# A change to a kernel

A Trainium2 kernel in raw Bass. Each change is traced through the code before it is run; then its result is given, and at the end why.

## The inputs

From the reference program:

~~~python
kernel_name = 'mk_gps_d1_gnn_r8_3eda02'
~~~

The reference program's inputs, by name, type and shape:

~~~text
x: float32 [6250, 256]
src: int32 [200000]
dst: int32 [200000]
L0_gnn_W: float32 [256, 256]
L0_gnn_att_src: float32 [8, 32]
L0_gnn_att_dst: float32 [8, 32]
L0_gnn_bias: float32 [256]
L0_mix_Wqkv: float32 [768, 256]
L0_mix_bqkv: float32 [768]
L0_mix_Wproj: float32 [256, 256]
L0_mix_bproj: float32 [256]
L0_mix_temperature: float32 [1, 8, 1, 1]
L0_ffn_gate_w: float32 [256, 16]
L0_ffn_gate_b: float32 [16]
L0_ffn_w1: float32 [16, 256, 512]
L0_ffn_b1: float32 [16, 512]
L0_ffn_w2: float32 [16, 512, 256]
L0_ffn_b2: float32 [16, 256]
L0_ffn_gamma: float32 [256]
L0_ffn_beta: float32 [256]
~~~

## The kernel

This version passes the check below. Parts that the changes do not touch are left out, as marked.

~~~python
from contextlib import ExitStack
import concourse.bass as bass
from concourse import mybir
F32 = mybir.dt.float32
BF16 = mybir.dt.bfloat16
I32 = mybir.dt.int32
U32 = mybir.dt.uint32
ALU = mybir.AluOpType
ACT = mybir.ActivationFunctionType
AXX = mybir.AxisListType.X
RMAX = bass.bass_isa.ReduceOp.max
P = 128
# ... lines 13 to 15 left out
H = 8
C = D // H
T = 50
# ... lines 19 to 21 left out
TILES_PER_CHUNK = 4
CHUNK = TILES_PER_CHUNK * P
CHUNKS = 392
STEPS = CHUNKS + BLOCKS - 1
ROW = D + H
V1 = C + 1
DIAGS = C // 2 + 1
HALF = H // 2
FEAT = (DIAGS - 1) * C
FCH = FEAT // P
WRAP = C + DIAGS - 1
# ... lines 33 to 44 left out
SCALE = float(C) ** 0.25
SLOPE = 0.2
PAD_DST = 1 << 20
R = 4
# ... lines 49 to 59 left out
assert CHUNKS * CHUNK >= E and CHUNKS == OCT * (T - 1)
def wait(eng, sem, value):
    if isinstance(value, int) and value <= 0:
        return
    eng.wait_ge(sem, value)
# ... lines 65 to 82 left out
    dve.tensor_tensor(m, st[:, :, 1], st[:, :, 4], ALU.subtract)
    dve.tensor_tensor(st[:, :, 0], st[:, :, 2], st[:, :, 5], ALU.add)
    dve.drain()
    dve.tensor_tensor(v, m, m, ALU.mult)
    dve.drain()
    dve.tensor_scalar(v, v, 0.25, None, ALU.mult)
    dve.tensor_tensor(m, st[:, :, 1], st[:, :, 4], ALU.add)
    dve.drain()
    dve.scalar_tensor_tensor(out=v, in0=st[:, :, 0], scalar=1.0 / D, in1=v, op0=ALU.mult, op1=ALU.add)
    dve.tensor_scalar(m, m, 0.5, None, ALU.mult)
    dve.drain()
def bcast_rows(ap, n):
    return ap.unsqueeze(0).broadcast_to([P, n])
def gps_layer(nc, x, src, dst, gnn_W, att_src, att_dst, gnn_bias, Wqkv, bqkv, Wproj, bproj, temperature,
              gate_w, gate_b, w1, b1, w2, b2, gamma, beta, out):
    top = ExitStack()
    def sb(name, shape, dt=F32, ctx=None):
        return (ctx or top).enter_context(nc.sbuf_tensor(name, shape, dt))
    def ps(name, shape, ctx):
        return ctx.enter_context(nc.psum_tensor(name, shape, F32))
    def sem(name, ctx=None):
        return (ctx or top).enter_context(nc.semaphore(name))
    with top:
        node_rows = nc.dram_tensor("node_rows", (T * P, ROW), F32).ap()
        qn_dram = nc.dram_tensor("qn_dram", (TQ * P, D), F32).ap()
        src_pad = nc.dram_tensor("src_pad", (CHUNKS, CHUNK), I32).ap()
        dst_pad = nc.dram_tensor("dst_pad", (CHUNKS, CHUNK), I32).ap()
        dst_bc = nc.dram_tensor("dst_bc", (4 * P, CHUNK), BF16).ap()
        slot_x = nc.dram_tensor("slot_x", ((SPARE + 1) * SLOT_ROWS, D), F32).ap()
        slot_y = nc.dram_tensor("slot_y", (SLOT_TILES * SLOT_ROWS, D), F32).ap()
        b1_cols = nc.dram_tensor("b1_cols", (NEXP, P, FF // P), F32).ap()
        resid = sb("resid", [P, T, D])
# ... lines 115 to 120 stand in the diff
        ident_bf = sb("ident_bf", [P, P], BF16)
        adm_parts = sb("adm_parts", [P, T, 3, 2 * H], BF16)
        b_gnn = sb("b_gnn", [P, D])
        acc = sb("acc", [P, T, ROW])
        early = ExitStack()
        wp_t = sb("wp_t", [P, 2, D], ctx=early)
        b_proj = sb("b_proj", [P, D], ctx=early)
        mix_w = sb("mix_w", [P, FCH, H, C], ctx=early)
        w_far = sb("w_far", [P, 2, P], ctx=early)
        w_lin = sb("w_lin", [P, 2, P], ctx=early)
        w_gram = sb("w_gram", [P, 2, P], ctx=early)
        k_col = sb("k_col", [P, 2], ctx=early)
        v_col = sb("v_col", [P, 2], ctx=early)
        c_col = sb("c_col", [P, 1], ctx=early)
        sel_sum = sb("sel_sum", [P, FEAT], ctx=early)
        sel_far = sb("sel_far", [P, P], ctx=early)
        head_ones = sb("head_ones", [P, P], ctx=early)
        W_Q = D + 2 * H
        HT = FEAT // 2
        GK = HT + 1
# ... lines 141 to 149 stand in the diff
        b_qkv = sb("b_qkv", [P, 3 * D], ctx=setup)
        ss_scale = sb("ss_scale", [P, 2 * H], ctx=setup)
        nrm_scale = sb("nrm_scale", [P, 2 * H], ctx=setup)
        mv = sb("mv", [P, T, 2], ctx=setup)
        rstd = sb("rstd", [P, T], ctx=setup)
        nmr = sb("nmr", [P, T], ctx=setup)
        a_s = sb("a_s", [P, T, H], ctx=setup)
        meet = sb("meet", [P, FCH + 1, C], ctx=setup)
        tg_sb = [sb(f"tg_sb{i}", [P, GK + P + 1], ctx=setup) for i in range(2)]
        with ExitStack() as c:
            raw = sb("raw", [P, 6, D], ctx=c)
            raw_w = sb("raw_w", [P, 2, D], ctx=c)
            raw_p = sb("raw_p", [P, 2, D], ctx=c)
            gw_t = sb("gw_t", [P, 2, D], ctx=c)
            att_bd = sb("att_bd", [P, 2, 2 * H], ctx=c)
            zrow = sb("zrow", [P, D], ctx=c)
            temp_b = sb("temp_b", [P, H], ctx=c)
            pad_i = sb("pad_i", [P, CHUNK], I32, ctx=c)
            pad_s = sb("pad_s", [P, CHUNK], I32, ctx=c)
            iota_i = sb("iota_i", [P, P], I32, ctx=c)
            iota_ci = sb("iota_ci", [P, 1], I32, ctx=c)
            b1_raw = sb("b1_raw", [NEXP * FF // P, P], ctx=c)
            b1_t = sb("b1_t", [P, NEXP * FF // P], ctx=c)
            st6 = sb("st6", [P, T, 6], ctx=c)
            once = sb("once", [P, 2 * C], ctx=c)
            p_meet = ps("s1_pmeet", [P, 512], c)
            pt = [ps(f"s1_pt{i}", [P, 512], c) for i in range(2)]
            pw = ps("s1_pw", [P, 512], c)
            x_zeroed = sem("x_zeroed", c)
            x_in = [sem(f"x_in{i}", c) for i in range(4)]
            x_rest_in = sem("x_rest_in", c)
            w_in = sem("w_in", c)
# ... lines 182 to 206 left out
            def _(sp):
# ... lines 208 to 219 left out
                for h in range(H):
                    p0 = (h % 4) * C
                    for k, a in enumerate((att_src, att_dst)):
                        sp.dma_start(att_bd[p0:p0 + C, h // 4, k * H + h:k * H + h + 1],
# ... lines 224 to 227 left out
                for lst, pad, pads in ((src, src_pad, pad_s), (dst, dst_pad, pad_i)):
# ... lines 229 to 231 left out
                    sp.dma_start(pad[full + 1:CHUNKS, :], pads[0:CHUNKS - full - 1, :]).then_inc(scratch_out, 16)
                sp.dma_start(slot_x[SPARE * SLOT_ROWS:(SPARE + 1) * SLOT_ROWS, :].rearrange("(t p) f -> p t f", p=P),
                             zrow[:].unsqueeze(1).broadcast_to([P, SLOT_ROWS // P, D])).then_inc(scratch_out, 16)
                for t in range(T, TQ):
                    sp.dma_start(qn_dram[t * P:(t + 1) * P, :], zrow[:]).then_inc(scratch_out, 16)
                sp.wait_ge(scratch_out, (9 + TQ - T) * 16)
                sp.wait_ge(copied, len(turns) + 1)
                sp.dma_start(b1_cols.rearrange("e p c -> p e c"), b1_t[:].rearrange("p (e c) -> p e c", e=NEXP)).then_inc(b1_out, 16)
                sp.wait_ge(b1_out, 16)
            @block.gpsimd
            def _(pool):
                pool.memset(ident[:], 0.0)
                pool.memset(ones[:], 1.0)
                pool.memset(valid[:], 1.0)
                pool.iota(iota_i[:], [[1, P]], base=0, channel_multiplier=0)
                pool.iota(iota_ci[:], [[1, 1]], base=0, channel_multiplier=1).then_inc(iotas, 1)
                pool.drain()
                pool.affine_select(out=ident[:], in_=ident[:], compare_op=ALU.not_equal, fill=1.0, base=0,
                                   pattern=[[-1, P]], channel_multiplier=1).then_inc(ident_ready, 1)
                pool.affine_select(out=valid[:], in_=valid[:], compare_op=ALU.is_ge, fill=0.0, base=N - 1,
                                   pattern=[[-P, T]], channel_multiplier=-1)
                for ap, vec, n in ((b_qkv, bqkv, 3 * D), (b_proj, bproj, D), (b_gnn, gnn_bias, D)):
                    pool.dma_start(ap[:], bcast_rows(vec, n)).then_inc(b_in, 16)
                pool.dma_start(temp_b[:], bcast_rows(temperature.rearrange("a h b c -> (a h b c)"), H)).then_inc(b_in, 16)
            @block.vector
            def _(dve):
                dve.memset(resid[:, NFULL:T, :], 0.0).then_inc(x_zeroed, 1)
                dve.memset(att_bd[:], 0.0).then_inc(att_zeroed, 1)
                dve.memset(pad_s[:], 0).then_inc(pads_set, 1)
                dve.memset(pad_i[:], PAD_DST).then_inc(pads_set, 1)
                dve.memset(zrow[:], 0.0).then_inc(pads_set, 1)
                dve.memset(ss_scale[:, 0:H], SCALE * SCALE)
                dve.memset(ss_scale[:, H:2 * H], 1.0)
                dve.memset(nrm_scale[:, H:2 * H], SCALE)
                dve.wait_ge(iotas, 1)
# ... lines 267 to 272 stand in the diff
                    dve.tensor_reduce(once[:, half * C:(half + 1) * C], ident[:].rearrange("p (j i) -> p i j", i=C), AXX, ALU.add)
                dve.memset(head_ones[:], 0.0)
                dve.memset(c_col[:], SCALE ** 4 * C_COEF)
                dve.drain()
                for j in range(HALF):
                    dve.memset(head_ones[j * C:(j + 1) * C, j * C:(j + 1) * C], 1.0)
                base = once[:, 0:1]
                dve.tensor_tensor(sel_sum[:].rearrange("p (d i) -> p d i", i=C), once[:, 0:C].unsqueeze(1).broadcast_to([P, DIAGS - 1, C]),
                                  bass.AP(base.tensor, base.offset, [[base.ap[0][0], P], [1, DIAGS - 1], [1, C]]), ALU.add).then_inc(sel_built, 1)
                id4 = ident[:].rearrange("p (j a b) -> p j a b", j=HALF, a=2)
                far4 = sel_far[:].rearrange("p (j a b) -> p j a b", j=HALF, a=2)
                for a in range(2):
                    dve.tensor_tensor(far4[:, :, a, :], id4[:, :, 0, :], id4[:, :, 1, :], ALU.add)
                dve.tensor_tensor(meet[:, FCH, :], once[:, 0:C], once[:, DIAGS - 1:DIAGS - 1 + C], ALU.add)
                for t in range(T):
                    if t % (NFULL // 4) == 0 and t < NFULL:
                        dve.wait_ge(x_in[t // (NFULL // 4)], 16)
                    if t == NFULL:
                        dve.wait_ge(x_rest_in, 16)
                    dve.bn_stats(st6[:, t, :], resid[:, t, :])
                dve.drain()
                moments(dve, mv, st6)
                dve.tensor_scalar(rstd[:], mv[:, :, 1], LN_EPS, None, ALU.add).then_inc(var_ready, 1)
                dve.wait_ge(std_ready, 1)
                dve.reciprocal(rstd[:], rstd[:])
                dve.drain()
                dve.scalar_tensor_tensor(out=nmr[:], in0=mv[:, :, 0], scalar=-1.0, in1=rstd[:], op0=ALU.mult, op1=ALU.mult)
                dve.wait_ge(b_in, 4 * 16)
                dve.tensor_scalar(nrm_scale[:, 0:H], temp_b[:], SCALE * SCALE, None, ALU.mult)
                dve.wait_ge(meet_turned, 1)
                dve.tensor_copy(meet[:, 0:FCH, :], p_meet[:, 0:FCH * C].rearrange("p (m i) -> p m i", i=C))
                dve.drain()
                dve.tensor_scalar(meet[0:C, 0, :], meet[0:C, 0, :], -0.5, None, ALU.mult)
            @block.tensor
            def _(pe):
                pe.wait_ge(ident_ready, 1)
                pe.wait_ge(sel_built, 1)
                for m in range(FCH):
                    mm = pe.transpose(p_meet[:, m * C:(m + 1) * C], sel_sum[0:C, m * P:(m + 1) * P], ident[0:C, 0:C])
# ... lines 312 to 339 left out
        def products(eng, feat, wrapped, u):
            base = wrapped[:, u, 0:1]
            whole = [base.ap[0][0], P]
            return eng.tensor_tensor(feat.rearrange("p (d i) -> p d i", i=C),
                                     bass.AP(base.tensor, base.offset, [whole, [0, DIAGS - 1], [1, C]]),
                                     bass.AP(base.tensor, base.offset, [whole, [1, DIAGS - 1], [1, C]]), ALU.mult)
        with ExitStack() as c:
# ... lines 347 to 374 left out
            ones_set = sem("ones_set", c)
# ... lines 376 to 398 left out
            def _(act):
                def normalise(t, s):
                    act.activation(xn[s][:], resid[:, bass.ds(t, 1), :].rearrange("p a f -> p (a f)"), ACT.Identity,
                                   bias=nmr[:, bass.ds(t, 1)], scale=rstd[:, bass.ds(t, 1)]).then_inc(xn_ready, 1)
                def take_xt(t, s):
                    act.wait_ge(xt_in_psum, t + 1)
                    wait(act, projected, t - 1)
                    act.copy(xt[s][:], p_t[:, 0:D].rearrange("p (a b) -> p a b", a=2)).then_inc(xt_ready, 1)
                def body(t, s):
                    act.wait_ge(projected, t + 1)
                    wait(act, row_out[s], (t - s) * 8)
# ... lines 410 to 413 left out
                    act.activation(sq[:], qk[s][:], ACT.Square).then_inc(squared, 1)
# ... lines 415 to 420 left out
                    wait(act, summed, t - 1)
                    act.activation(vm[s][:], v[s][:], ACT.Copy, scale=mask[s][:])
                    act.wait_ge(k_ready, t + 1)
                    act.activation(km[s][:].rearrange("p (h e) -> p h e", h=H), kk[s][:, :, 0:C], ACT.Copy,
                                   scale=mask[s][:]).then_inc(masked, 1)
# ... lines 426 to 436 left out
            def _(pe):
# ... lines 438 to 442 left out
                def turn(t, s):
                    pe.wait_ge(xn_ready, t + 1)
                    wait(pe, xt_ready, t)
                    pe.transpose(p_t[:, 0:P], xn[s][:, 0:P], ident[:])
                    pe.transpose(p_t[:, P:D], xn[s][:, P:D], ident[:]).then_inc(xt_in_psum, 1)
                def sums(t, s):
# ... lines 449 to 454 left out
                    for u in range(H):
                        mm = add_sum(p_main[u // 4][(u % 4) * C:(u % 4 + 1) * C, :], vm[s][:, u * C:(u + 1) * C], feat[s][:, u, :])
                    mm.then_inc(summed, 1)
                def body(t, s):
                    pe.wait_ge(xt_ready, t + 1)
                    wait(pe, row_ready, t)
                    wait(pe, qkv_taken, t)
# ... lines 462 to 481 left out
                for m in range(FCH):
                    pe.matmul(p_t[0:C, 0:H * C], meet[:, m, :], mix_w[:, m, :, :].rearrange("p h e -> p (h e)"), start=(m == 0), stop=False,
                              skip_group_check=True)
                for g in range(2):
                    mm = pe.matmul(p_t[0:C, g * P:(g + 1) * P], meet[:, FCH, :], w_far[:, g, :], start=False, stop=(g == 1), skip_group_check=True)
                mm.then_inc(met, 1)
            @block.vector
            def _(dve):
# ... lines 490 to 501 left out
                def body(t, s):
                    first = isinstance(t, int) and t == 0
                    dve.wait_ge(projected, t + 1)
                    wait(dve, masked, t - 1)
                    wait(dve, pool_feats, t - 1)
# ... lines 507 to 509 left out
                    if not first:
                        wait(dve, summed, t - 2)
                        features(t - 1, 1 - s, (0, 1))
                    dve.wait_ge(squared, t + 1)
                    dve.tensor_reduce(nrm[:], sq[:].rearrange("p (h e) -> p h e", e=C), AXX, ALU.add)
# ... lines 515 to 525 left out
                    dve.tensor_tensor(kk[s][:, :, 0:C], qk[s][:, D:2 * D].rearrange("p (h e) -> p h e", h=H),
                                      inv[s][:, H:2 * H].unsqueeze(2).broadcast_to([P, H, C]), ALU.mult)
# ... lines 528 to 530 left out
                    wait(dve, summed, t - 1)
                    dve.tensor_copy(k1[s][:, :, 0:P].rearrange("p g (j e) -> p g j e", e=C), kk[s][:, :, 0:C].rearrange("p (g j) e -> p g j e", g=2))
                    dve.tensor_copy(kk[s][:, :, C:WRAP], kk[s][:, :, 0:WRAP - C]).then_inc(k_ready, 1)
# ... lines 534 to 553 left out
                dve.tensor_scalar(mix_w[0:C, 0, :, :], p_t[0:C, 0:H * C].rearrange("p (h e) -> p h e", h=H), -0.25, None, ALU.mult)
            @block.gpsimd
            def _(pool):
                def body(t, s):
                    pool.wait_ge(k_ready, t + 1)
                    wait(pool, q_out[s], (t - s) * 8)
                    pool.tensor_tensor(qst[s][:].rearrange("p (h e) -> p h e", h=H), qk[s][:, 0:D].rearrange("p (h e) -> p h e", h=H),
                                       inv[s][:, 0:H].unsqueeze(2).broadcast_to([P, H, C]), ALU.mult).then_inc(q_ready, 1)
                    wait(pool, summed, t - 1)
# ... lines 563 to 566 left out
                    pool.tensor_tensor(tail[:, :, 0, :, :], k4[:, :, :, 0:C], k4[:, :, :, DIAGS - 1:WRAP], ALU.mult)
                    pool.tensor_copy(tail[:, :, 1, :, :], k4[:, :, :, 0:C]).then_inc(pool_feats, 1)
# ... lines 569 to 580 left out
        with ExitStack() as c:
            fd = sb("fd", [1, CHUNKS], I32, ctx=c)
            fdf = sb("fdf", [1, CHUNKS], ctx=c)
            ci = sb("ci", [1, CHUNKS], I32, ctx=c)
            cf = sb("cf", [1, CHUNKS], ctx=c)
            scol = sb("scol", [P, G4], ctx=c)
            cmp = sb("cmp", [P, G4, CHUNKS], ctx=c)
# ... lines 588 to 590 left out
            cidx = sb("cidx", [P, G4], I32, ctx=c)
            quad = sb("quad", [P, G4], I32, ctx=c)
            slotcol = sb("slotcol", [P, G4], ctx=c)
            needcol = sb("needcol", [P, G4], ctx=c)
            d_rows = [sb(f"d_rows{i}", [P, CHUNK], I32, ctx=c) for i in range(G4)]
# ... lines 596 to 601 left out
            p_b = ps("p_b", [P, 512], c)
            p_slot = ps("p_slot", [P, 512], c)
            p_need = ps("p_need", [P, 512], c)
# ... lines 605 to 622 left out
                sp.dma_start(fd[:], dst_pad[:, 0:1].rearrange("c a -> a c"), allow_slow_non_contiguous=True).then_inc(first_in, 16)
                for g in range(G4):
                    sp.wait_ge(rows_taken, g + 1)
                    sp.dma_start(dst_bc[g * P:(g + 1) * P, :], d_bf[g][:]).then_inc(dst_out, 16)
                sp.wait_ge(dst_out, G4 * 16)
            @block.gpsimd
            def _(pool):
                pool.iota(ci[:], [[1, CHUNKS]], base=0, channel_multiplier=0).then_inc(chunk_nr, 1)
                pool.wait_ge(gmax_part, 1)
                pool.partition_all_reduce(gmax_all[:], gmax[:], P, RMAX).then_inc(gmax_ready, 1)
                pool.wait_ge(b_ready, 1)
                for g in range(G4):
                    pool.indirect_dma_start(d_rows[g][:], None, dst_pad, bass.IndirectOffsetOnAxis(ap=cidx[:, g:g + 1], axis=0)).then_inc(rows_in[g], 16)
            @block.vector
            def _(dve):
                dve.tensor_reduce(gmax[:], a_s[:].rearrange("p t h -> p h t"), AXX, ALU.max).then_inc(gmax_part, 1)
                dve.wait_ge(first_in, 16)
                dve.wait_ge(chunk_nr, 1)
                dve.tensor_scalar(fd[:], fd[:], P.bit_length() - 1, None, ALU.arith_shift_right)
                dve.tensor_copy(cf[:], ci[:])
                for g in range(G4):
                    dve.tensor_scalar(scol[:, g:g + 1], iota_col[:], float(g * P), None, ALU.add)
                dve.drain()
                dve.tensor_copy(fdf[:], fd[:])
                dve.drain()
                dve.tensor_tensor(fdf[:], fdf[:], cf[:], ALU.add).then_inc(g_ready, 1)
                dve.wait_ge(g_spread, 1)
                for g in range(G4):
                    dve.tensor_scalar(cmp[:, g, 1:CHUNKS], p_g[:, 1:CHUNKS], scol[:, g:g + 1], None, ALU.is_le)
                dve.drain()
                dve.tensor_reduce(ccol[:], cmp[:, :, 1:CHUNKS], AXX, ALU.add)
                dve.drain()
# ... lines 655 to 661 stand in the diff
                dve.drain()
                dve.tensor_copy(slotcol[:], quad[:])
                dve.drain()
                dve.scalar_tensor_tensor(out=slotcol[:], in0=slotcol[:], scalar=-float(R), in1=ccol[:], op0=ALU.mult, op1=ALU.add).then_inc(b_ready, 1)
                dve.wait_ge(gmax_ready, 1)
                dve.tensor_tensor(shift[:], adm[:, :, 0:H], gmax_all[:].unsqueeze(1).broadcast_to([P, T, H]), ALU.add)
                dve.memset(acc[:], 0.0)
                dve.drain()
                dve.scalar_tensor_tensor(out=adm[:, :, H:2 * H], in0=shift[:], scalar=SLOPE, in1=shift[:], op0=ALU.mult, op1=ALU.max)
                dve.drain()
                for part in range(3):
                    dve.tensor_copy(adm_parts[:, :, part, :], adm[:])
                    dve.drain()
                    if part < 2:
# ... lines 676 to 683 stand in the diff
                    dve.drain()
                    dve.tensor_copy(d_f[:], d_rows[g][:])
                    dve.drain()
                    dve.tensor_scalar(d_f[:], d_f[:], b128[:, g:g + 1], float(P), ALU.subtract, ALU.min).then_inc(rows_ready, 1)
                    dve.drain()
                    dve.tensor_scalar(d_bf[g][:].rearrange("c (u p) -> c u p", u=TILES_PER_CHUNK),
                                      d_f[:].rearrange("c (p u) -> c u p", u=TILES_PER_CHUNK), -1.0, None, ALU.max).then_inc(rows_taken, 1)
                    dve.wait_ge(rows_turned, g + 1)
                    dve.tensor_scalar(dst_t[:, g * P:(g + 1) * P, :].rearrange("p s u -> p u s"), p_d[:].rearrange("p (u s) -> p u s", u=4),
                                      -1.0, None, ALU.max).then_inc(lists_ready, 1)
            @block.tensor
            def _(pe):
                pe.wait_ge(g_ready, 1)
                pe.matmul(p_g[:, 0:CHUNKS], ones[0:1, :], fdf[:], start=True, stop=True).then_inc(g_spread, 1)
                pe.wait_ge(b_ready, 1)
                for g in range(G4):
                    for bank, col in ((p_b, bcol), (p_slot, slotcol), (p_need, needcol)):
                        mm = pe.matmul(bank[0:1, g * P:(g + 1) * P], col[:, g:g + 1], ident[:], start=True, stop=True)
                mm.then_inc(b_turned, 1)
                for g in range(G4):
                    pe.wait_ge(rows_ready, g + 1)
                    wait(pe, lists_ready, g)
                    d3 = d_f[:].rearrange("c (p u) -> c u p", u=TILES_PER_CHUNK)
                    for u in range(TILES_PER_CHUNK):
                        mm = pe.transpose(p_d[:, u * P:(u + 1) * P], d3[:, u, :], ident[:])
                    mm.then_inc(rows_turned, 1)
        setup.close()
        TC = TILES_PER_CHUNK
        with ExitStack() as c:
# ... lines 713 to 718 stand in the diff
            lg = [sb(f"lg{i}", [P, TC, H], ctx=c) for i in range(2)]
            qs = sb("qs", [P, GT4, D], ctx=c)
            q_t = [sb(f"q_t{i}", [P, GW], ctx=c) for i in range(2)]
            q_gram = [sb(f"q_gram{i}", [P, GW], ctx=c) for i in range(2)]
            r_norm = [sb(f"r_norm{i}", [P, GW], ctx=c) for i in range(2)]
            feat = [sb(f"qfeat{i}", [P, GW], ctx=c) for i in range(FR)]
            y_t = [sb(f"y_t{i}", [P, GW], ctx=c) for i in range(2)]
            p_m = [ps(f"p_m{i}", [P, 512], c) for i in range(2)]
            p_scr = [ps(f"p_scr{i}", [P, GW], c) for i in range(SCR)]
            p_y = ps("p_y", [P, GW], c)
            q_in = sem("q_in", c)
            act_filled = sem("act_filled", c)
            act_freed = sem("act_freed", c)
            dve_filled = sem("dve_filled", c)
            dve_freed = sem("dve_freed", c)
            feat_used = sem("feat_used", c)
            y_summed = sem("y_summed", c)
            y_scaled = sem("y_scaled", c)
            idx_in = [sem(f"idx_in{i}", c) for i in range(R)]
            chunks_in = sem("chunks_in", c)
            gather_opened = sem("gather_opened", c)
            gathered = [sem(f"gathered{i}", c) for i in range(R)]
            sel_ready = sem("sel_ready", c)
            dst_in = [sem(f"dst_in{i}", c) for i in range(R)]
            sel_t_ready = sem("sel_t_ready", c)
            dst_spread = sem("dst_spread", c)
            logit_ready = sem("logit_ready", c)
            weight_ready = sem("weight_ready", c)
            msg_ready = sem("msg_ready", c)
            msg_summed = sem("msg_summed", c)
            acc_added = sem("acc_added", c)
            block = c.enter_context(nc.Block())
# ... lines 751 to 771 left out
            def bank_free(pe, n, name):
# ... lines 773 to 775 left out
                if old in by_act:
                    wait(pe, act_freed, act_count(n - back, old))
                else:
                    wait(pe, dve_freed, dve_count(n - back, old))
            def slot(name):
                return squared.index(name) % FR
            def slot_free(act, n, name):
                f = squared.index(name)
                old, back = (f - FR, 0) if f >= FR else (max(range(f, NF, FR)), 1)
                wait(act, feat_used, (n - back) * NF + (old + 1))
            def p_e(j):
                return p_m[j % 2][:, 512 - TC * 2 * H:512]
            def chunk_in(ch, j):
                return (ch - j) * (16 * TC // R) + 16 * TC
            @block.gpsimd
            def _(pool):
                def last_use(ch):
                    return pool.value_load(first_row[0:1, bass.ds(ch - (R - 1), 1)], min_val=1, max_val=STEPS)
                def body(ch, j, done):
                    if done is not None:
                        pool.wait_ge(msg_ready, done)
                    pool.wait_ge(idx_in[j], (ch - j) * (16 // R) + 16)
                    pool.sem_inc(gather_opened, 1)
                    for u in range(TC):
                        pool.indirect_dma_start(rows_g[:, j, u, :], None, node_rows,
                                                bass.IndirectOffsetOnAxis(ap=idx[j][:, u:u + 1], axis=0)).then_inc(gathered[j], 16)
                for j in range(R):
                    body(j, j, None)
                with pool.Fori(1, CHUNKS // R) as i:
                    done = [last_use(i * R + j) for j in range(R)]
                    for j in range(R):
                        body(i * R + j, j, done[j])
            @block.sync
            def _(sp):
                def fetch(ch, j):
                    sp.dma_start(idx[j][:], src_pad[bass.ds(ch, 1), :].rearrange("a (p u) -> (a p) u", u=TC)).then_inc(idx_in[j], 16)
                def arrived(ch, j):
                    sp.wait_ge(gathered[j], chunk_in(ch, j))
                    sp.sem_inc(chunks_in, 1)
                for j in range(R):
                    fetch(j, j)
                for j in range(R):
                    arrived(j, j)
                    fetch(R + j, j)
                with sp.Fori(1, CHUNKS // R - 1) as i:
                    for j in range(R):
                        arrived(i * R + j, j)
                        fetch(i * R + R + j, j)
                for j in range(R):
                    arrived(CHUNKS - R + j, j)
            @block.scalar
            def _(act):
                def load(n):
# ... lines 829 to 834 stand in the diff
                def take_norm(n, g):
                    act.wait_ge(act_filled, act_count(n, f"N{g}"))
                    act.activation(r_norm[g][:], bank(f"N{g}")[:], ACT.Identity, bias=c_col[:]).then_inc(act_freed, 1)
                def square(n, name):
                    act.wait_ge(act_filled, act_count(n, name))
                    slot_free(act, n, name)
                    act.activation(feat[slot(name)][:], bank(name)[:], ACT.Square).then_inc(act_freed, 1)
                def square_pairs(n, g, m):
                    for h in range(HALF):
                        square(n, f"P{g}{m}{h}")
                def query(n, k):
                    if k == 0:
                        take_queries(n, 0)
                        take_queries(n, 1)
                        load(n + 1)
                    elif k == 1:
                        square_pairs(n, 0, 0)
                    elif k == 2:
                        square_pairs(n, 0, 1)
                    elif k == 3:
                        take_norm(n, 0)
                    elif k == 4:
                        square_pairs(n, 0, 2)
                        take_norm(n, 1)
                    elif k == 5:
                        square_pairs(n, 0, 3)
                    elif k == 6:
                        square(n, "S0")
                    elif k in (7, 8):
                        square_pairs(n, 1, k - 7)
                    elif k in (10, 11):
                        square_pairs(n, 1, k - 8)
                    elif k == 12:
                        square(n, "S1")
                def body(s, k, n, last):
                    j = k % R
# ... lines 871 to 893 stand in the diff
                    dve.tensor_tensor(sel[j][:], iota_bf[:].unsqueeze(1).broadcast_to([P, TC, P]),
                                      d.unsqueeze(2).broadcast_to([P, TC, P]), ALU.is_equal).then_inc(sel_ready, 1)
                def block_of(s):
                    return dve.value_load(blk_row[0:1, bass.ds(s, 1)], min_val=0, max_val=T - 1)
                def accumulate(s, j, b):
                    a = acc[:, bass.ds(b, 1), :].rearrange("p a f -> p (a f)")
                    dve.wait_ge(msg_summed, s + 1)
                    dve.tensor_tensor(a, a, p_m[j % 2][:, 0:ROW], ALU.add).then_inc(acc_added, 1)
                def add_mix(n, t2):
                    dve.wait_ge(dve_filled, dve_count(n, f"O{t2}"))
                    r = resid[:, bass.ds(n * GT4 + 2 * t2, 2), :]
                    dve.tensor_tensor(r, r, bank(f"O{t2}")[:].rearrange("p (t f) -> p t f", t=2), ALU.add).then_inc(dve_freed, 1)
                    dve.drain()
                    dve.tensor_tensor(r, r, b_proj[:].unsqueeze(1).broadcast_to([P, 2, D]), ALU.add)
                def times_gram(n, g):
                    dve.wait_ge(dve_filled, dve_count(n, f"G{g}"))
                    dve.scalar_tensor_tensor(out=q_gram[g][:], in0=bank(f"G{g}")[:], scalar=k_col[:, g:g + 1], in1=q_t[g][:],
                                             op0=ALU.add, op1=ALU.mult).then_inc(dve_freed, 1)
                def invert_norm(n, g):
                    dve.wait_ge(act_freed, act_count(n, f"N{g}"))
                    dve.reciprocal(r_norm[g][:], r_norm[g][:])
                def scale_y(n, g):
                    dve.wait_ge(y_summed, n * 2 + (g + 1))
                    dve.scalar_tensor_tensor(out=y_t[g][:], in0=p_y[:], scalar=v_col[:, g:g + 1], in1=r_norm[g][:],
                                             op0=ALU.add, op1=ALU.mult).then_inc(y_scaled, 1)
                def query(k, n, last):
                    if last is not None and k == 0:
                        add_mix(last, 0)
                        if not (isinstance(last, int) and last == GROUPS_Q - 1):
                            add_mix(last, 1)
                    if n is None:
                        return
                    if k == 2:
                        times_gram(n, 0)
                    elif k == 3:
                        times_gram(n, 1)
                    elif k == 4:
                        invert_norm(n, 0)
                    elif k == 5:
                        invert_norm(n, 1)
                    elif k == 9:
                        scale_y(n, 0)
                    elif k == 14:
                        scale_y(n, 1)
                def body(s, k, n, last):
                    j = k % R
                    if not (isinstance(s, int) and s < 2):
                        b = block_of(s - 2)
# ... lines 942 to 948 stand in the diff
                    g3 = rows_g[:, bass.ds(slot, 1), :, :].rearrange("p a u f -> p (a u) f")
                    pe3 = p_e(j).rearrange("p (u a) -> p u a", u=TC)
                    l = lg[j % 2]
                    dve.tensor_tensor(l[:], g3[:, :, D:ROW], pe3[:, :, 0:H], ALU.add)
                    dve.drain()
                    dve.scalar_tensor_tensor(out=l[:], in0=l[:], scalar=SLOPE, in1=l[:], op0=ALU.mult, op1=ALU.max)
                    dve.drain()
                    dve.tensor_tensor(l[:], l[:], pe3[:, :, H:2 * H], ALU.subtract).then_inc(logit_ready, 1)
                    if not (isinstance(s, int) and s < 2):
                        accumulate(s - 2, j - 2, b)
                    query(k, n, last)
# ... lines 960 to 966 stand in the diff
                for s in (STEPS - 2, STEPS - 1):
                    dve.drain()
                    accumulate(s, s % R, block_of(s))
                dve.drain()
            @block.tensor
            def _(pe):
                def block_of(s):
                    return pe.value_load(blk_row[0:1, bass.ds(s, 1)], min_val=0, max_val=T - 1)
                def spread(s, j, b):
                    wait(pe, logit_ready, s)
                    pe.wait_ge(sel_t_ready, s + 1)
                    for u in range(TC):
                        for part in range(3):
                            mm = pe.matmul(p_e(j)[:, u * 2 * H:(u + 1) * 2 * H], sel_t[j % 2][:, u * P:(u + 1) * P],
                                           adm_parts[:, bass.ds(b, 1), part, :].rearrange("p a f -> p (a f)"), start=(part == 0), stop=(part == 2))
                    mm.then_inc(dst_spread, 1)
                def aggregate(s, j):
                    wait(pe, acc_added, s - 1)
                    pe.wait_ge(msg_ready, s + 1)
                    pe.wait_ge(sel_ready, s + 1)
                    for u in range(TC):
                        mm = pe.matmul(p_m[j % 2][:, 0:ROW], sel[j][:, u, :], msg[j % 2][:, u, :], start=(u == 0), stop=(u == TC - 1))
                    mm.then_inc(msg_summed, 1)
                def turn_queries(n, g):
                    if g == 0:
                        pe.wait_ge(q_in, n * 16 + 16)
                    bank_free(pe, n, f"T{g}")
                    for t in range(GT4):
                        mm = pe.transpose(bank(f"T{g}")[:, t * P:(t + 1) * P], qs[:, t, g * P:(g + 1) * P], ident[:])
                    mm.then_inc(act_filled, 1)
                def sum_pairs(n, g, m):
                    pe.wait_ge(act_freed, act_count(n, f"T{g}"))
                    for h in range(HALF):
                        name = f"P{g}{m}{h}"
                        rows = slice(h * C, (h + 1) * C)
                        bank_free(pe, n, name)
                        pe.matmul(bank(name)[:], sel_sum[rows, m * P:(m + 1) * P], q_t[g][rows, :], start=True, stop=True).then_inc(act_filled, 1)
                def weigh(n, g, m):
                    if m == 0:
                        wait(pe, y_scaled, n * 2 + g)
                    for h in range(HALF):
                        name = f"P{g}{m}{h}"
                        pe.wait_ge(act_freed, act_count(n, name))
                        pe.matmul(p_y[h * C:(h + 1) * C, :], mix_w[:, m, g * HALF + h, :], feat[slot(name)][:], start=(m == 0), stop=False,
# ... lines 1011 to 1089 left out
        early.close()
# ... lines 1091 to 1094 left out
        places = sb("places", [P, 2, T], I32, ctx=late)
        y_places = sb("y_places", [P, 2, T], I32, ctx=late)
        exp_row = sb("exp_row", [1, P], I32, ctx=late)
        tile_row = sb("tile_row", [1, P], I32, ctx=late)
        g_b = sb("g_b", [P, D], ctx=late)
        be_b = sb("be_b", [P, D], ctx=late)
        with ExitStack() as c:
# ... lines 1102 to 1124 left out
            offs_i = sb("offs_i", [1, NEXP], I32, ctx=c)
            ti = sb("ti", [P, NEXP], I32, ctx=c)
# ... lines 1127 to 1176 left out
            def _(dve):
                def scale(ph):
                    for g in range(ph * GROUPS, (ph + 1) * GROUPS):
                        a4 = acc[:, g * GT:(g + 1) * GT, 0:D].rearrange("p t (h e) -> p t h e", h=H)
                        dve.tensor_tensor(a4, a4, acc[:, g * GT:(g + 1) * GT, D:ROW].unsqueeze(3).broadcast_to([P, GT, H, C]), ALU.mult).then_inc(scaled, 1)
                def residual(ph):
# ... lines 1183 to 1189 left out
                    if ph + AHEAD < PHASES:
                        scale(ph + AHEAD)
# ... lines 1192 to 1207 left out
                for ph in range(AHEAD):
                    scale(ph)
# ... lines 1210 to 1212 left out
                dve.tensor_scalar(offs[:], iota_row[:, 0:NEXP], float(EXP_TILES * SLOT_ROWS), None, ALU.mult)
# ... lines 1214 to 1216 left out
                def choose(ph):
# ... lines 1218 to 1231 left out
                    for k in range(2):
                        dve.tensor_tensor(oh[k][:, span, :], idf[:, span, k:k + 1].broadcast_to([P, TP, NEXP]),
                                          iota_row[:, 0:NEXP].unsqueeze(1).broadcast_to([P, TP, NEXP]), ALU.is_equal)
# ... lines 1235 to 1271 left out
                dve.tensor_scalar(tf[:], iota_row[:, 0:NEXP], -float(EXP_TILES * SLOT_ROWS), None, ALU.mult)
# ... lines 1273 to 1275 left out
                dve.tensor_scalar(tf[:], tf[:], float(SLOT_ROWS - 1), None, ALU.add)
# ... lines 1277 to 1286 left out
                dve.tensor_scalar(moved[:], iota_row[:, 0:NEXP], float(EXP_TILES), None, ALU.mult)
# ... lines 1288 to 1290 left out
                dve.tensor_scalar(moved[:], moved[:], float(SLOT_ROWS), None, ALU.mult)
                dve.tensor_tensor(used[:], ends[:, NEXP - 1:NEXP], iota_col[:], ALU.is_gt)
                dve.drain()
                dve.tensor_scalar(ecmp[:], base[:], iota_col[:], None, ALU.is_le)
# ... lines 1295 to 1300 left out
                dve.scalar_tensor_tensor(out=begin[:], in0=ecol[:, 0:1], scalar=float(EXP_TILES), in1=begin[:], op0=ALU.mult, op1=ALU.subtract)
                dve.drain()
                dve.scalar_tensor_tensor(out=begin[:], in0=begin[:], scalar=float(SPARE), in1=iota_col[:], op0=ALU.subtract, op1=ALU.add)
# ... lines 1304 to 1306 left out
                dve.tensor_scalar(ecol[:, 1:2], begin[:], float(SPARE), None, ALU.add).then_inc(ecol_ready, 1)
# ... lines 1308 to 1329 left out
            def _(act):
                def body(u, s):
                    act.wait_ge(x_turned, u + 1)
                    wait(act, logits, u - 1)
# ... lines 1334 to 1343 left out
            def _(pe):
                def turn(u, s):
                    pe.wait_ge(xl_ready, 2 * u + 2)
                    wait(pe, xt_ready, u - 1)
# ... lines 1348 to 1351 left out
                def gate(u, s):
                    pe.wait_ge(xt_ready, u + 1)
                    if u % (TP // 2) == 0:
                        wait(pe, logits_taken, u // (TP // 2) - 1)
# ... lines 1356 to 1362 left out
                def rank(ph):
                    pe.wait_ge(tri_ready, 1)
                    pe.wait_ge(cnt_ready, ph + 1)
                    wait(pe, places_ready, ph - 1)
                    c2 = cnt[:].rearrange("p t e -> p (t e)")
                    pe.matmul(p_r[ph % 2][:, 0:PC], tri[:], c2, start=True, stop=True)
                    pe.matmul(p_r[ph % 2][:, PC:2 * PC], ones[:], c2, start=True, stop=True).then_inc(ranked, 1)
# ... lines 1370 to 1384 left out
            def _(pool):
                pool.affine_select(out=tri[:], in_=ones[:], compare_op=ALU.is_ge, fill=0.0, base=-1,
                                   pattern=[[1, P]], channel_multiplier=-1).then_inc(tri_ready, 1)
                def bias(ph):
# ... lines 1389 to 1392 left out
                for ph in range(AHEAD):
                    bias(ph)
                for ph in range(PHASES):
                    if ph + AHEAD < PHASES:
                        bias(ph + AHEAD)
# ... lines 1398 to 1404 left out
        with ExitStack() as c:
# ... lines 1406 to 1431 left out
            def _(sp):
                def body(t, s):
                    e = sp.value_load(exp_row[0:1, bass.ds(t, 1)], min_val=0, max_val=NEXP - 1)
                    q = sp.value_load(tile_row[0:1, bass.ds(t, 1)], min_val=0, max_val=SPARE)
                    wait(sp, x_turned, t - WR + 1)
                    sp.dma_start(xs[s][:], slot_x[bass.ts(q, SLOT_ROWS), :].rearrange("(p a) f -> p a f", a=HALVES)).then_inc(x_in[s], 16)
                    wait(sp, y_ready, t - WR + 1)
# ... lines 1439 to 1446 left out
            def _(pe):
                def turn(t, s):
                    pe.wait_ge(x_in[s], (t - s) * (16 // WR) + 16)
                    wait(pe, xt_ready, t)
# ... lines 1451 to 1455 left out
                def first(t, s):
                    pe.wait_ge(w_in[s], w_loaded(t, s))
                    pe.wait_ge(xt_ready, t + 1)
                    wait(pe, ht_ready, t - 1)
# ... lines 1460 to 1464 left out
                def second(t, s):
                    pe.wait_ge(ht_ready, t + 1)
                    wait(pe, y_ready, t - 1)
# ... lines 1468 to 1482 left out
            def _(act):
                def body(t, s):
                    act.wait_ge(hidden, t + 1)
                    act.wait_ge(w_in[s], w_loaded(t, s))
                    wait(act, y_in_psum, t - 1)
                    for m in range(KF):
                        a = act.activation(ht[s % 2][:, m, :], p_h[s % 2][:, m * SLOT_ROWS:(m + 1) * SLOT_ROWS], ACT.Relu, bias=ba[s][:, m:m + 1])
# ... lines 1490 to 1492 left out
            def _(dve):
                def turned(t, s):
                    dve.wait_ge(x_turned, t + 1)
                    wait(dve, hidden, t - 1)
                    dve.tensor_copy(xst[s % 2][:].rearrange("p k r -> p (k r)"), p_x[:]).then_inc(xt_ready, 1)
                def body(t, s):
# ... lines 1499 to 1502 left out
                    wait(dve, y_out[s % 2], (t - s % 2) * 8)
# ... lines 1504 to 1516 left out
        with ExitStack() as c:
# ... lines 1518 to 1532 left out
            def _(pool):
                for t in range(BLOCKS):
                    wait(pool, ya_used, t - YR + 1)
# ... lines 1536 to 1610 left out
~~~

## The check

Each version is built for the chip and then run in the instruction-level simulator with its race detector on. The run must end, and the outputs must be finite and agree with the reference within bounds. A version can fail by a data race, a semaphore race, a deadlock, NaN or inf, wrong values, a read of memory that it has not written, or a refusal by the build. The simulator fills memory that was never written with NaN and refuses most reads of bytes that still belong to an earlier tile.

## Change 1, to the kernel above

~~~diff
--- before.py
+++ after.py
@@ -115,6 +115,7 @@
         ident = sb("ident", [P, P])
         iota_row = sb("iota_row", [P, P])
         iota_col = sb("iota_col", [P, 1])
+        iota_neg = sb("iota_neg", [P, 1])
         ones = sb("ones", [P, P])
         valid = sb("valid", [P, T])
         iota_bf = sb("iota_bf", [P, P], BF16)
@@ -141,9 +142,10 @@
         G4 = 4
         SP_ = G4 * P
         dst_t = sb("dst_t", [P, SP_, TILES_PER_CHUNK], BF16, ctx=early)
-        blk_row = sb("blk_row", [1, SP_], I32, ctx=early)
-        need_row = sb("need_row", [1, SP_], I32, ctx=early)
-        first_row = sb("first_row", [1, CHUNKS], I32, ctx=early)
+        tables = sb("tables", [2 * C + 1, SP_], I32, ctx=early)
+        blk_row = tables[0:1, :]
+        need_row = tables[C:C + 1, :]
+        first_row = tables[2 * C:2 * C + 1, 0:CHUNKS]
         setup = ExitStack()
         adm = sb("adm", [P, T, 2 * H], ctx=setup)
         w_cat = sb("w_cat", [P, 2, 2 * D + 2 * D + 2 * H], ctx=setup)
@@ -267,6 +269,7 @@
                 dve.tensor_copy(iota_row[:], iota_i[:])
                 dve.tensor_copy(iota_bf[:], iota_i[:])
                 dve.tensor_copy(iota_col[:], iota_ci[:])
+                dve.tensor_scalar(iota_neg[:], iota_ci[:], -1.0, None, ALU.mult)
                 dve.wait_ge(ident_ready, 1)
                 dve.tensor_copy(ident_bf[:], ident[:])
                 for half in range(2):
@@ -655,7 +658,7 @@
                 dve.tensor_copy(cidx[:], ccol[:])
                 dve.tensor_tensor(bcol[:], scol[:], ccol[:], ALU.subtract)
                 dve.tensor_scalar(needcol[:], ccol[:], 1.0, None, ALU.add)
-                dve.tensor_copy(first_row[:], fdf[:])
+                dve.tensor_copy(first_row, fdf[:])
                 dve.drain()
                 dve.tensor_scalar(quad[:], cidx[:], R.bit_length() - 1, None, ALU.arith_shift_right)
                 dve.tensor_scalar(b128[:], bcol[:], float(P), None, ALU.mult)
@@ -676,8 +679,8 @@
                         dve.tensor_tensor(adm[:], adm[:], adm_parts[:, :, part, :], ALU.subtract)
                         dve.drain()
                 dve.wait_ge(b_turned, 1)
-                dve.tensor_scalar(blk_row[:], p_b[0:1, :], float(T - 1), None, ALU.min)
-                dve.tensor_copy(need_row[:], p_need[0:1, :])
+                dve.tensor_scalar(blk_row, p_b[0:1, :], float(T - 1), None, ALU.min)
+                dve.tensor_copy(need_row, p_need[0:1, :])
                 for g in range(G4):
                     dve.wait_ge(rows_in[g], 16)
                     wait(dve, rows_turned, g)
@@ -713,6 +716,7 @@
             idx = [sb(f"idx{i}", [P, TC], I32, ctx=c) for i in range(R)]
             rows_g = sb("rows_g", [P, R, TC, ROW], ctx=c)
             msg = [sb(f"msg{i}", [P, TC, ROW], ctx=c) for i in range(2)]
+            apart = sb("apart", [P, TC * P], BF16, ctx=c)
             dst_all = [sb(f"dst_all{i}", [P, TC * P], BF16, ctx=c) for i in range(R)]
             sel = [sb(f"sel{i}", [P, TC, P], ctx=c) for i in range(R)]
             sel_t = [sb(f"sel_t{i}", [P, TC * P], BF16, ctx=c) for i in range(2)]
@@ -829,6 +833,11 @@
                     act.dma_start(qs[:], qn_dram[bass.ts(n, GW), :].rearrange("(t p) f -> p t f", p=P)).then_inc(q_in, 16)
                 def load_dst(s, j):
                     act.dma_start(dst_all[j][:], dst_bc[bass.ds(s, 1), :].broadcast_to([P, TC * P])).then_inc(dst_in[j], 16)
+                def select_turned(s, j):
+                    act.wait_ge(dst_in[j], (s - j) * (16 // R) + 16)
+                    act.activation(apart[:], dst_all[j][:], ACT.Square, bias=iota_neg[:])
+                    wait(act, dst_spread, s - 1)
+                    act.activation(sel_t[j % 2][:], apart[:], ACT.Relu, bias=ones[:, 0:1], scale=-1.0).then_inc(sel_t_ready, 1)
                 def take_queries(n, g):
                     act.wait_ge(act_filled, act_count(n, f"T{g}"))
                     act.copy(q_t[g][:], bank(f"T{g}")[:]).then_inc(act_freed, 1)
@@ -871,23 +880,21 @@
                     wait(act, msg_summed, s - 1)
                     act.wait_ge(logit_ready, s + 1)
                     act.activation(msg[j % 2][:, :, D:ROW], lg[j % 2][:], ACT.Exp).then_inc(weight_ready, 1)
-                    act.wait_ge(sel_t_ready, s + 1)
                     load_dst(s + R, j)
+                    select_turned(s + 2, (j + 2) % R)
                     if n is not None:
                         query(n, k)
                 load(0)
                 for j in range(R):
                     load_dst(j, j)
+                for j in range(2):
+                    select_turned(j, j)
                 rounds(act, body)
                 for j in range(R):
                     act.wait_ge(dst_in[j], (STEPS // R + 1) * 16)
                 act.wait_ge(q_in, (GROUPS_Q + 1) * 16)
             @block.vector
             def _(dve):
-                def select_turned(s, j):
-                    dve.wait_ge(dst_in[j], (s - j) * (16 // R) + 16)
-                    wait(dve, dst_spread, s - 1)
-                    dve.tensor_scalar(sel_t[j % 2][:], dst_all[j][:], iota_col[:], None, ALU.is_equal).then_inc(sel_t_ready, 1)
                 def select(s, j):
                     wait(dve, msg_summed, s - R + 1)
                     d = dst_t[:, bass.ds(s, 1), :].rearrange("p s u -> p (s u)")
@@ -942,7 +949,6 @@
                     need = dve.value_load(need_row[0:1, bass.ds(s, 1)], min_val=1, max_val=CHUNKS)
                     slot = (need - 1) & (R - 1)
                     j1 = (j + 1) % R
-                    select_turned(s + 1, j1)
                     select(s + 1, j1)
                     dve.wait_ge(chunks_in, need)
                     dve.wait_ge(dst_spread, s + 1)
@@ -960,7 +966,6 @@
                     dve.wait_ge(weight_ready, s + 1)
                     m4 = msg[j % 2][:, :, 0:D].rearrange("p u (h e) -> p u h e", h=H)
                     dve.tensor_tensor(m4, g3[:, :, 0:D].rearrange("p u (h e) -> p u h e", h=H), msg[j % 2][:, :, D:ROW].unsqueeze(3).broadcast_to([P, TC, H, C]), ALU.mult).then_inc(msg_ready, 1)
-                select_turned(0, 0)
                 select(0, 0)
                 rounds(dve, body)
                 dve.wait_ge(dst_spread, STEPS + 1)
~~~

### Trace

1. The hunks, in order.
- New `iota_neg` [P,1] fp32 in `top`.
- `blk_row`, `need_row` and `first_row` become views of `tables` [2C+1, 512] int32, at partitions 0, C and 2C.
- DVE writes `iota_neg` from `iota_ci`.
- `first_row`, `blk_row` and `need_row` are written through the views.
- New single buffer `apart` [P, 512] bf16.
- ACT gains `select_turned`: Square into `apart`, then Relu into `sel_t`, incrementing `sel_t_ready`.
- The ACT body loses its wait on `sel_t_ready` and gains `select_turned(s + 2, (j + 2) % R)`; two prologue calls are added.
- DVE loses its `select_turned` definition and both calls.

2. Who writes `iota_neg` before ACT reads it? `dve.tensor_scalar(iota_neg[:], iota_ci[:], -1.0, None, ALU.mult)` stands after `dve.wait_ge(iotas, 1)`, and that increment rides on the iota writing `iota_ci`. The reader is in a much later Block, after `setup.close()`. `ones` comes from the first Block's pool memset. Both live in `top`, so both are valid biases.

3. Are the table views legal? `H = 8` and `mv`/bn uses agree with D = 256 (`xn` halves `0:P`, `P:D`), so C = 32. `tables` has 65 partitions and the views start at 0, 32 and 64. These are quadrant starts. `dve.tensor_copy(need_row, p_need[0:1, :])` reads PSUM partition 0 and writes SBUF partition 32, one channel, partitions taken from dim 0. `first_row` gets 392 int32 from `fdf` [1, 392]. The widths match: 512 and 512. The readers `need_row[0:1, bass.ds(s, 1)]` and `first_row[0:1, ...]` slice the views and land on the same rows. Three rows of 2048, 2048 and 1568 bytes per partition become one of 2048, a saving of 3616 bytes; `apart` costs 1024 and `iota_neg` is tiny. Space does not grow in the edge phase.

4. Are the values the same? `dst_bc` holds integers clamped to -1..128, exact in bf16. Square with bias -p gives (d - p)^2: 0 on a match, at least 1 otherwise. bf16 keeps 0 and 1 exactly, and rounding of larger squares stays above 1. Relu(1 - a) is 1 for 0 and 0 for anything else. For d = -1, p = 0 the square is 1 and the result 0. The selection equals `is_equal`.

5. The counts of `dst_in`. Prologue loads 0..3 put 16 on each slot. `select_turned(0, 0)` waits (0-0)*4+16 = 16; `select_turned(1, 1)` waits 16. Body s=0 loads chunk 4 into slot 0, then calls `select_turned(2, 2)`, waiting 16. Body s=2, j=2 loads chunk 6 to slot 2 (32), then `select_turned(4, 0)` waits (4-0)*4+16 = 32, filled by the load from body 0. Middle trip s=100, j=0: `select_turned(102, 2)` waits 100*4+16 = 416 = 26 loads; slot 2's loads are 2, 6, ..., 102, which is 26. Last trip s=STEPS-1 calls index STEPS+1, below STEPS+R-1, the highest load. No deadlock arises, and slot parity holds since (j+2)%2 = j%2.

6. Does dropping `act.wait_ge(sel_t_ready, s + 1)` expose `dst_all[j]` to `load_dst(s + R, j)`? Body s still has `act.wait_ge(logit_ready, s + 1)`. DVE makes that increment after `dve.wait_ge(dst_spread, s + 1)`, and PE makes that after `pe.wait_ge(sel_t_ready, s + 1)`. That increment is on Relu number s, which follows Square number s on a strict FIFO engine. The chain closes the overwrite. Only one load per slot is outstanding against a wait, so the `dst_in` waits keep a single meaning.

7. Is `sel_t[j % 2]` overwritten too early? `select_turned(s)` waits `dst_spread` at s-1, so spread s-2, the earlier user of that half, has finished. For s = 0 and 1 no earlier user exists. At body s the wait is s+1, already reached through `logit_ready`; PE needs `sel_t_ready` s+2 for the next spread and the prologue supplied 2 for spreads 0 and 1. PE reads stay ordered.

8. What goes away with DVE's block? Its waits on `dst_in` and `dst_spread` s-1. The body still waits `dst_spread` at s+1 before reading `p_e`, and the end waits `STEPS + 1`. `select` has its own `msg_summed` wait. Nothing else leaned on the removed waits.

9. The new neighbours on ACT:
`act.activation(apart[:], dst_all[j][:], ACT.Square, bias=iota_neg[:])`
`wait(act, dst_spread, s - 1)`
`act.activation(sel_t[j % 2][:], apart[:], ACT.Relu, ...)`.
The second activation reads all 512 columns the first wrote. What orders the read behind the write's completion? The Square has no `then_inc`, and there is no `act.drain()`. The wait between them concerns PE's spread s-2, an event that does not depend on this Square. For s = 0 and 1 the helper `wait` returns at once for value <= 0, so nothing stands between. For body s = 0 it waits `dst_spread` >= 1, which `logit_ready` >= 1 had already established before the Square was issued.

10. Does ACT's in-order queue suffice? The Trainium skill's VectorE page warns that a same-engine read-after-write is not made safe by the pipeline: consecutive DVE operations read the writer's tail stale, and it reports a ScalarE accumulator output used as the next operand's `scale` read stale as well. Strict FIFO gives start order, not landed bytes. The kernel treats its other dependent pairs accordingly: `l[:]` in the DVE body has a drain between each write and read, and `add_mix` drains between its two writes of `r`. The pair on `apart` has neither drain nor semaphore, in every call, from `select_turned(0, 0)` on.

11. The write-after-read on `apart` between calls: the next Square follows the earlier Relu, which between bodies is confirmed complete through `sel_t_ready` and `logit_ready` some steps later; in the prologue FIFO alone stands there. This is secondary to step 10.

12. Weighing: tables, values, counts and slot reuse all close. The unordered write and read of `apart` on ACT is present on every schedule and is met at the first prologue call. A detector that requires completion between dependent operations of one engine should report a data race there.

Verdict before the run: it fails with a data race (chance of passing: 8 in 100).

### Result

The version failed with a data race.

~~~text
RaceCondition: Single-core race (core 0)
READ(apart) without proper synchronization with prior op WRITE(apart) which is Activation instruction #483, but this READ is only synchronized with Activation instructions through #477.
Prior Instruction I-1515 : ACT Activation wait:S[dst_in0]>=16 out=[dt.bfloat16@apart_set:[[512, 128], [1, 512]]] in=[dt.bfloat16@dst_all0_set:[[512, 128], [1, 512]], dt.float32@iota_neg_set:[[1, 128], [1, 1]], 1, 0] func=ActivationFunctionType.Square 
Current Instruction I-1516 : ACT Activation out=[dt.bfloat16@sel_t0_set:[[512, 128], [1, 512]]] in=[dt.bfloat16@apart_set:[[512, 128], [1, 512]], dt.float32@ones_set:[[128, 128], [1, 1]], -1, 0] func=ActivationFunctionType.Relu  update:S[sel_t_ready]++1
~~~

## Trying a fix

Steps 9 and 10 found this. I-1516, the Relu, reads `apart` with ACT known complete only through #477, while I-1515, the Square, is #483. A completion point must separate the pair; another before the Square also covers step 11's reuse of the single buffer.

~~~diff
--- before.py
+++ after.py
@@ -835,6 +835,8 @@
                     act.dma_start(dst_all[j][:], dst_bc[bass.ds(s, 1), :].broadcast_to([P, TC * P])).then_inc(dst_in[j], 16)
                 def select_turned(s, j):
+                    act.drain()
                     act.wait_ge(dst_in[j], (s - j) * (16 // R) + 16)
                     act.activation(apart[:], dst_all[j][:], ACT.Square, bias=iota_neg[:])
+                    act.drain()
                     wait(act, dst_spread, s - 1)
                     act.activation(sel_t[j % 2][:], apart[:], ACT.Relu, bias=ones[:, 0:1], scale=-1.0).then_inc(sel_t_ready, 1)
~~~

The drain after the Square completes its write before the Relu reads `apart`, in the prologue and in every body. The drain at the head completes the previous Relu before the buffer is overwritten. No count, buffer or cross-engine wait changes, so steps 5 to 7 still hold on counts and slots. The remaining risk is a second fault later in the run, such as in the views of `tables`; it seems small. Chance of passing: 88 in 100.

The patched version passed the check.

The run confirms that the two drains together satisfy the check; the patched version was not run on a chip. The drain after the Square cures the reported fault. The drain before it also settles the reuse of `apart`, but no run tested either alone, so the need for the first is not proven. The rest of the change is kept.

## Why change 1 failed

The deciding rule comes from the message: off TensorE, a dependent read on one engine needs the completion of the write, and queue order is not accepted. Before the change a single DVE `is_equal` wrote `sel_t` straight from `dst_all`, so there was no intermediate to order.

Chip harm is unclear. The Trainium skill's VectorE page states that same-engine read-after-write is unsafe without a semaphore or an intervening operation. Its measured ScalarE case is an accumulator output used as `scale`, and its measured tile case is a DVE read of the previous write's tail. A full 512-column ScalarE read starting at column 0 is neither case, and was not run on a chip.

The trace in hindsight. The verdict before the run was right. Steps 9 and 10 decided it: no increment, no drain, and a wait that is empty for s = 0.

Step 11 is false: "between bodies is confirmed complete through `sel_t_ready` and `logit_ready`". Body s+1 issues Square s+3 after `logit_ready` >= s+2, which implies `sel_t_ready` >= s+2, so Relus 0 to s+1. The preceding Relu is number s+2 and is not covered. On the printed waits, FIFO alone stands there in the bodies of the failing version as well; most of PE's body is left out, so a wait there that covers this Relu in some bodies cannot be excluded. The patched version puts a drain between that Relu and the next Square.

The counts of steps 5 and 7 recompute correctly. The passing run supports the conclusions on views, values and counts reached in steps 3 to 8.

To carry over. When one operation is split into two dependent ones through a new scratch buffer on one engine, look for a drain or a completion wait between write and read. Then count which earlier reader the next overwrite's waits really cover.
